# A change to a kernel

A Trainium2 kernel in raw Bass. Each change is traced through the code before it is run; then its result is given, and at the end why.

## The inputs

From the reference program:

~~~python
kernel_name = 'mk_prb_d2_jaxref_r8_58c9eb'
~~~

The reference program's inputs, by name, type and shape:

~~~text
L0_attn_hidden_states: float32 [2, 1024, 128]
L0_attn_q_w: float32 [768, 128]
L0_attn_k_w: float32 [768, 128]
L0_attn_v_w: float32 [192, 128]
L0_attn_a_w: float32 [6, 128]
L0_attn_b_w: float32 [6, 128]
L0_attn_g_w: float32 [192, 128]
L0_attn_o_w: float32 [128, 192]
L0_attn_conv_q_w: float32 [768, 4]
L0_attn_conv_k_w: float32 [768, 4]
L0_attn_conv_v_w: float32 [192, 4]
L0_attn_A_log: float32 [6]
L0_attn_dt_bias: float32 [6]
L0_attn_norm_weight: float32 [192]
L0_ffn_Wqkv: float32 [6, 128, 3072]
L0_ffn_q_scale: float32 [6, 64]
L0_ffn_k_scale: float32 [6, 64]
L0_ffn_Wo: float32 [6, 1024, 128]
L0_ffn_ln_g: float32 [6, 128]
L0_ffn_ln_b: float32 [6, 128]
L0_ffn_W1: float32 [6, 128, 682]
L0_ffn_b1: float32 [6, 682]
L0_ffn_W2: float32 [6, 341, 128]
L0_ffn_b2: float32 [6, 128]
L1_attn_Wq: float32 [128, 128]
L1_attn_bq: float32 [128]
L1_attn_Wk: float32 [128, 128]
L1_attn_bk: float32 [128]
L1_attn_Wv: float32 [128, 128]
L1_attn_bv: float32 [128]
L1_attn_Wo: float32 [128, 128]
L1_attn_bo: float32 [128]
L1_ffn_col_emb: float32 [16, 128]
L1_ffn_gate_w1: float32 [128, 64]
L1_ffn_gate_b1: float32 [64]
L1_ffn_gate_w2: float32 [64, 16]
L1_ffn_gate_b2: float32 [16]
L1_ffn_W_cols: float32 [16, 128, 32]
L1_ffn_b_cols: float32 [16, 32]
L1_ffn_proj_w: float32 [512, 128]
L1_ffn_proj_b: float32 [128]
L1_ffn_ln_g: float32 [128]
L1_ffn_ln_b: float32 [128]
~~~

## The kernel

This version passes the check below. Parts that the changes do not touch are left out, as marked.

~~~python
from contextlib import ExitStack
from dataclasses import dataclass
import numpy as np
import concourse.bass as bass
from concourse import mybir
F32 = mybir.dt.float32
BF16 = mybir.dt.bfloat16
I32 = mybir.dt.int32
ALU = mybir.AluOpType
ACT = mybir.ActivationFunctionType
AX = mybir.AxisListType.X
P = 128
BATCH, SEQ, D = 2, 1024, 128
NT = BATCH * SEQ // P
# ... lines 15 to 17 left out
def buffers(nc, ctx):
    taken = []
    def sb(name, shape, dt=F32):
        return ctx.enter_context(nc.sbuf_tensor(name, shape, dt))
    def ps(name, shape, dt=F32):
        return ctx.enter_context(nc.psum_tensor(name, shape, dt))
    def sem(name):
        taken.append(nc.alloc_semaphore(name))
        return taken[-1]
    def clear():
        if taken:
            nc.clear_and_free_semaphores(taken)
            nc.all_engine_barrier()
    ctx.callback(clear)
    return sb, ps, sem
RSQRT_STEPS = 15
def rsqrt(eng, y, x, tmp, low, shift, done, n, tick):
    def step(ins, k):
        ins.then_inc(done, 1)
        eng.wait_ge(done, n + k)
        eng.sem_inc(tick, 1)
    step(eng.tensor_scalar(x, x, shift, low, ALU.add, ALU.max), 1)
    step(eng.tensor_scalar(y.bitcast(I32), x.bitcast(I32), -0.5, float(0x5F3759DF), ALU.mult, ALU.add), 2)
    step(eng.tensor_scalar(x, x, -0.5, None, ALU.mult), 3)
    for i in range(3):
        step(eng.tensor_tensor(tmp, y, y, ALU.mult), 4 * i + 4)
        step(eng.tensor_tensor(tmp, tmp, x, ALU.mult), 4 * i + 5)
        step(eng.tensor_scalar(tmp, tmp, 1.5, None, ALU.add), 4 * i + 6)
        last = eng.tensor_tensor(y, tmp, y, ALU.mult)
        if i < 2:
            step(last, 4 * i + 7)
    last.then_inc(done, 1)
def normalise(nc, x, xn, xnT, ident, tag, begin_loads):
    GT = 4
    with ExitStack() as ctx:
        sb, ps, sem = buffers(nc, ctx)
        st = sb(tag + "_st", [P, NT, 6])
        mv = sb(tag + "_mv", [P, NT, 2])
        rstd = sb(tag + "_rstd", [P, NT])
        tmp = sb(tag + "_tmp", [P, NT])
        tp = [ps(f"{tag}_tp{i}", [P, GT, P]) for i in range(2)]
        st_rdy, mv_rdy, rs_rdy, xn_rdy, tp_done, xnT_rdy, tick = (sem(f"{tag}_{s}") for s in (
            "st_rdy", "mv_rdy", "rs_rdy", "xn_rdy", "tp_done", "xnT_rdy", "tick"))
        block = ctx.enter_context(nc.Block())
        @block.sync
        def _(sp):
            begin_loads(sp)
        @block.vector
        def _(dve):
            for t in range(NT):
                dve.bn_stats(st[:, t, :], x[:, t, :]).then_inc(st_rdy, 1)
            dve.wait_ge(st_rdy, NT)
            for t in range(NT):
                dve.bn_aggr(mv[:, t, :], st[:, t, :]).then_inc(mv_rdy, 1)
            dve.wait_ge(mv_rdy, NT)
            rsqrt(dve, rstd[:], mv[:, :, 1], tmp[:], 0.0, 1e-5, rs_rdy, 0, tick)
            dve.wait_ge(rs_rdy, RSQRT_STEPS)
            for t in range(NT):
                dve.tensor_scalar(xn[:, t, :], x[:, t, :], mv[:, t, 0:1], rstd[:, t:t + 1], ALU.subtract, ALU.mult).then_inc(xn_rdy, 1)
        @block.tensor
        def _(pe):
            for g in range(NT // GT):
                pe.wait_ge(xn_rdy, GT * g + GT)
                if g >= 2:
                    pe.wait_ge(xnT_rdy, g - 1)
                for k in range(GT):
                    mm = pe.transpose(tp[g % 2][:, k, :], xn[:, GT * g + k, :], ident[:])
                mm.then_inc(tp_done, 1)
        @block.scalar
        def _(act):
            for g in range(NT // GT):
# ... lines 89 to 100 stand in the diff
        rinv = sb("rinv", [P, 2 * GH, NT])
        cleared = sem("cleared")
        with ExitStack() as first:
            xnT = first.enter_context(nc.sbuf_tensor("xnT", [P, BATCH, KCONV - 1 + SEQ], F32))
            wsb, _, wsem = buffers(nc, first)
            w_qkv = wsb("d_w_qkv", [P, 2 * KD + VD])
            w_abg = wsb("d_w_abg", [P, 2 * GH + VD])
# ... lines 108 to 111 left out
            w_ld = wsem("d_w_ld")
            def load_weights(sp):
                for dst, src in ((w_qkv[:], dram["d_w_qkv"]), (w_abg[:], dram["d_w_abg"]), (w_conv[:], dram["d_w_conv"]),
                                 (dt_bias[:], dram["d_dt_bias"].broadcast_to([P, GH])),
                                 (a_log[:], dram["d_a_log"].broadcast_to([P, GH])), (tri[:], dram["d_tri"])):
                    sp.dma_start(dst, src).then_inc(w_ld, 16)
            with nc.Block() as block:
                @block.sync
                def _(sp):
                    load_inputs(sp)
                @block.gpsimd
                def _(pool):
                    pool.memset(xnT[:, :, 0:KCONV - 1], 0.0)
                    pool.memset(vT[:], 0.0).then_inc(cleared, 1)
                    pool.wait_ge(cleared, 1)
            normalise(nc, x, xn, lambda t, n: xnT[:, t // TB, KCONV - 1 + P * (t % TB):KCONV - 1 + P * (t % TB + n)], ident, "n0",
                      load_weights)
# ... lines 129 to 135 stand in the diff
NBLK = 2 * GH + len(VB)
LEVELS = 7
FIRST, LAST = 4, LEVELS - 1
BLK = 1 << FIRST
# ... lines 140 to 145 left out
def delta_inputs(nc, ident, xnT, qT, kT, vT, gate, beta, rinv, decay, weights):
    beta, logdecay = beta
    with ExitStack() as ctx:
        sb, ps, sem = buffers(nc, ctx)
        w_qkv, w_abg, w_conv, dt_bias, a_log, tri, w_ld = weights
# ... lines 151 to 166 left out
        init = sem("d_init")
# ... lines 168 to 185 left out
        tick = {e: sem(f"d_tick_{e}") for e in ("pe", "act", "dve", "pool")}
# ... lines 187 to 194 left out
        block = ctx.enter_context(nc.Block())
# ... lines 196 to 338 left out
        def _(pool):
            pool.wait_ge(ssq_rdy, 1)
            flat = rinv[:].rearrange("p f t -> p (f t)")
            rsqrt(pool, flat, ssq[:], rs_tmp[:], 0.0, 1e-6, rinv_step, 0, tick["pool"])
            pool.wait_ge(rinv_step, RSQRT_STEPS)
            pool.tensor_scalar(rinv[:, 0:GH, :], rinv[:, 0:GH, :], float(HK) ** -0.5, None, ALU.mult).then_inc(rinv_rdy, 1)
            pool.wait_ge(rinv_rdy, 1)
def delta_chunks(nc, spare, ident, identb, kqT, vT, gate, beta, logdecay, rinv, decay, dram):
    with ExitStack() as ctx:
        sb, ps, sem = buffers(nc, ctx)
# ... lines 349 to 397 left out
        TILE = 2 * BLK
        block = ctx.enter_context(nc.Block())
# ... lines 400 to 410 left out
        def heads(bank, n=P, k=HALF, at=0):
# ... lines 412 to 423 left out
        def _(sp):
            sp.dma_start(tri[:], dram["d_tri"]).then_inc(const_ld, 16)
            sp.dma_start(causal[:], dram["d_causal"]).then_inc(const_ld, 16)
            sp.dma_start(blocks[:], dram["d_blocks"][:, FIRST, :]).then_inc(const_ld, 16)
            sp.dma_start(eye[:], dram["ident"][0:BLK, 0:BLK].rearrange("(o i) c -> o i c", o=1).broadcast_to([PROBS, BLK, BLK]))\
              .then_inc(const_ld, 16)
            def blocks_in(m):
                sp.wait_ge(amt_rdy, PAIRS * m + PAIRS)
                if m >= 2:
                    sp.wait_ge(bm_ld, 16 * (m - 1))
                sp.dma_start(rows_of(lower_out[m % 2]), amt[m % AMT][:, :, 0, :]).then_inc(ao_done, 16)
                sp.wait_ge(ao_done, 16 * (m + 1))
                if m >= 2:
                    sp.wait_ge(bx_rdy, m - 1)
                sp.dma_start(bm[m % 2][:], diagonal_of(lower_out[m % 2])).then_inc(bm_ld, 16)
            def inverses_back(m):
                sp.wait_ge(bx_rdy, m + 1)
                if m >= 2:
                    sp.wait_ge(ic_rdy, m - 1)
                for h in range(GH):
                    sp.dma_start(inv16[m % 2][:, h, :], bx[m % 2][P // BLK * h:P // BLK * (h + 1), :, :]).then_inc(inv_ld[m % 2], 16)
            blocks_in(0)
            for m in range(UNITS):
                if has(m + 1):
                    blocks_in(m + 1)
                inverses_back(m)
# ... lines 450 to 785 left out
        def _(pool):
            def block_inverse(m, lo, hi):
# ... lines 788 to 791 left out
                if lo == 0:
                    pool.wait_ge(const_ld, 64)
# ... lines 794 to 803 left out
                if hi == BLK - 1:
                    pool.sem_inc(bx_rdy, 1)
# ... lines 806 to 821 left out
            for s in range(-3, UNITS + 1):
                if has(s - 1):
                    fade_state(s - 1)
                if has(s + 2):
# ... lines 826 to 907 stand in the diff
    causal = np.where(t < r, np.float32(NEG), np.float32(0))
# ... lines 909 to 911 left out
def pack_delta_weights(q_w, k_w, v_w, a_w, b_w, g_w, o_w, conv_q_w, conv_k_w, conv_v_w):
    w_qkv = np.ascontiguousarray(np.concatenate([q_w, k_w, v_w], 0).T)
    w_abg = np.ascontiguousarray(np.concatenate([a_w, b_w, g_w], 0).T)
    conv = np.zeros((NBLK * P, KCONV), np.float32)
    conv[0:2 * KD + VD] = np.concatenate([conv_q_w, conv_k_w, conv_v_w], 0)
    wo = np.zeros((len(VB) * P, D), np.float32)
# ... lines 918 to 920 left out
DEPTH, HEADS, DH, WIN = 6, 16, 64, 32
INNER = HEADS * DH
DFF = int(D * 4 * 2 / 3)
HP = HEADS // 2
NWIN = P // WIN
FB = [(0, 128), (128, 128), (256, DFF - 256)]
# ... lines 927 to 932 left out
NWC = C_B2 + 1
WPARTS = [(0, 1300), (1300, 2600), (2600, 3900), (3900, NWC)]
TILES = DEPTH * NT
GT = 4
GROUPS = TILES // GT
FIRST_SLOT, LAST_SLOT = -3, TILES + 5
RN = 2 * HEADS + GT
NEWTON = 14
def group_at(n, offset):
    k, r = divmod(n - 5 - offset, GT)
    return k if r == 0 and 0 <= k < GROUPS else None
# ... lines 944 to 950 stand in the diff
        wts = [sb(f"l_wts{i}", [P, NWC]) for i in range(2)]
# ... lines 952 to 954 left out
        sq = sb("l_sq", [P, 2, 512])
        ss = [sb(f"l_ss{i}", [P, RN]) for i in range(2)]
# ... lines 957 to 964 left out
        vw = [sb(f"l_vw{i}", [P, NWIN, 512]) for i in range(2)]
        mx = sb("l_mx", [P, HEADS])
        rs = [sb(f"l_rs{i}", [P, HEADS]) for i in range(2)]
        sd = sb("l_sd", [P, HEADS, 2 * WIN])
        pn = [sb(f"l_pn{i}", [P, HP, 2, 2 * WIN]) for i in range(2)]
        pT = sb("l_pT", [P, HP, P])
        oS = sb("l_oS", [P, 2, 512])
        oT = sb("l_oT", [P, HP, P])
        xt = sb("l_xt", [P, GT, D])
        st = sb("l_st", [P, GT, 6])
        mv = sb("l_mv", [P, GT, 2])
# ... lines 976 to 989 stand in the diff
        init = sem("l_init")
        h0_done, h0_rdy = sem("l_h0_done"), sem("l_h0_rdy")
        tab_rdy = sem("l_tab_rdy")
# ... lines 993 to 995 left out
        s_done, mx_rdy, sd_rdy, e_rdy, rs_sum, rs_rdy = (sem("l_" + s) for s in (
            "s_done", "mx_rdy", "sd_rdy", "e_rdy", "rs_sum", "rs_rdy"))
        v_done, v_rdy, vw_rdy = (sem("l_" + s) for s in ("v_done", "v_rdy", "vw_rdy"))
        pT_done, pT_rdy, pv_done, oS_rdy, oT_done, oT_rdy, y_done, h_rdy = (sem("l_" + s) for s in (
            "pT_done", "pT_rdy", "pv_done", "oS_rdy", "oT_done", "oT_rdy", "y_done", "h_rdy"))
        x_done, x_rdy, st_rdy, mv_rdy, var_rdy, xn_rdy, xnT_done, xnT_rdy = (sem("l_" + s) for s in (
# ... lines 1002 to 1006 left out
        block = ctx.enter_context(nc.Block())
        def w_of(m):
            return wts[(m // NT) % 2]
# ... lines 1010 to 1012 left out
        def group_cols(k):
# ... lines 1014 to 1027 stand in the diff
                             dram["l_scales"][layer:layer + 1].broadcast_to([P, 4 * DH])).then_inc(tab_ld[layer % 2], 16)
            def spread_values(m):
# ... lines 1030 to 1033 left out
                else:
                    sp.wait_ge(init, 2)
                for e in range(2):
                    r = DH * e
                    if m % TB:
                        sp.dma_start(vw[p][r:r + WIN, 0, :], vn[1 - p][P - WIN:P, e, :]).then_inc(vw_rdy, 16)
                    sp.dma_start(vw[p][r + WIN:r + DH, 0, :], vn[p][0:WIN, e, :]).then_inc(vw_rdy, 16)
                    sp.dma_start(vw[p][r:r + DH, 2, :], vn[p][WIN:WIN + DH, e, :]).then_inc(vw_rdy, 16)
                    if e == 0:
# ... lines 1043 to 1051 stand in the diff
                weights(1, part)
            for n in range(FIRST_SLOT, LAST_SLOT + 1):
                layer, t = n // NT + 1, n % NT
                if n >= NT and t == 0 and layer < DEPTH:
                    sp.wait_ge(rope_rdy, 4 * n)
                    tables(layer)
                if n >= NT and 6 <= t < 10 and layer < DEPTH:
                    sp.wait_ge(f_done, 4 * (layer - 1))
                    weights(layer, t - 6)
                if has(n + 1):
                    spread_values(n + 1)
        @block.tensor
        def _(pe):
# ... lines 1065 to 1071 stand in the diff
                        pe.wait_ge(f_rdy, k + 1)
                        if k % 2 == 1:
                            pe.wait_ge(side_rdy, k // 2 + 1)
                if i >= 2:
                    pe.wait_ge(sq_rdy, i - 1)
                    pe.wait_ge(rope_rdy, i - 1)
# ... lines 1078 to 1083 stand in the diff
                    elif m == 1:
                        pe.wait_ge(v_rdy, e + 1)
                    pe.matmul(O[e][:], cols(m), w_of(m)[:, C_V + 512 * e:C_V + 512 * e + 512],
# ... lines 1087 to 1092 stand in the diff
                              start=True, stop=False, skip_group_check=True)
            def scores(m, pairs):
# ... lines 1095 to 1109 left out
            def turn_probs(m, half):
                if half == 1:
                    pe.wait_ge(e_rdy, m + 1)
                    if m >= 1:
                        pe.wait_ge(oT_rdy, 2 * m)
# ... lines 1115 to 1177 left out
            def bank_free(n, bank):
                if has(n + 1):
                    pe.wait_ge(v_rdy, 2 * (n + 1) + bank + 1)
                else:
                    pe.wait_ge(oS_rdy, 2 * min(n, TILES) - 1 + bank)
            def group_in(n, k):
                b, c = group_cols(k)
                pe.wait_ge(h_rdy, GT * k + GT)
# ... lines 1186 to 1197 left out
            def gates(k, i):
                c0, cn = FB[i]
                c = C_W1 + DFF + c0
                pe.matmul(O[i % 2][0:cn, :], wts[(k // 4) % 2][:, c:c + cn], xnT[:], start=True, stop=True).then_inc(g_done, 1)
            def linears(k, i):
                c0, cn = FB[i]
                c = C_W1 + c0
                pe.matmul(O[(i + 1) % 2][0:cn, :], wts[(k // 4) % 2][:, c:c + cn], xnT[:], start=True, stop=True).then_inc(a_done, 1)
            def narrow(k):
                pe.wait_ge(u_rdy, 3 * k + 3)
                for f, (c0, cn) in enumerate(FB):
                    last = pe.matmul(O[0][:], wts[(k // 4) % 2][0:cn, C_W2 + D * f:C_W2 + D * f + D], u[0:cn, f, :],
                                     start=(f == 0), stop=(f == len(FB) - 1))
                last.then_inc(f_done, 1)
            def turn_back(n, k):
                pe.wait_ge(f_rdy, k + 1)
                bank_free(n, 1)
# ... lines 1215 to 1227 stand in the diff
                    pe.wait_ge(xnT_rdy, k + 1)
                    for i in range(2):
                        bank_free(n - 1, i)
# ... lines 1231 to 1236 stand in the diff
                    k = group_at(n, 3)
                    pe.wait_ge(gl_rdy, 3 * k + 1)
# ... lines 1239 to 1245 left out
                if has(n):
                    scores(n, range(HP))
                if has(n - 1):
                    turn_probs(n - 1, 1)
# ... lines 1250 to 1255 stand in the diff
                    turn_qk(n + 1, 0)
# ... lines 1257 to 1262 stand in the diff
                    turn_qk(n + 1, 3)
                if group_at(n, 0) is not None:
# ... lines 1265 to 1274 left out
                    linears(k, 2)
                if group_at(n, 4) is not None and group_at(n, 4) >= GROUPS - 4:
# ... lines 1277 to 1282 stand in the diff
        def _(act):
            def square(m, j):
# ... lines 1285 to 1288 left out
                act.activation(sq[:, j % 2, :], A[j % 2][:], ACT.Square).then_inc(sq_rdy, 1)
            def keep_pT(m, half):
# ... lines 1291 to 1293 left out
                act.activation(pT[:, 4 * half:4 * half + 4, :].rearrange("p a q -> p (a q)"), T[half][:], ACT.Copy).then_inc(pT_rdy, 1)
# ... lines 1295 to 1301 left out
            def keep_oT(m):
                if m >= 1:
                    act.wait_ge(y_done, m)
                for half in range(2):
                    act.wait_ge(oT_done, 2 * m + half + 1)
                    act.activation(oT[:, 4 * half:4 * half + 4, :].rearrange("p a q -> p (a q)"), T[half][:], ACT.Copy).then_inc(oT_rdy, 1)
            def keep_qkT(m, c):
# ... lines 1309 to 1319 left out
                act.activation(dst, src, ACT.Copy).then_inc(qkT_rdy, 1)
            def keep_v(m):
# ... lines 1322 to 1325 left out
                for e in range(2):
                    act.wait_ge(v_done, 2 * m + e + 1)
                    act.activation(vn[m % 2][:, e, :], O[e][:], ACT.Copy).then_inc(v_rdy, 1)
            def keep_x(k):
                act.wait_ge(x_done, k + 1)
                act.wait_ge(xn_rdy, k)
                act.activation(xt[:].rearrange("p a d -> p (a d)"), O[0][:], ACT.Copy).then_inc(x_rdy, 1)
            def keep_norm(k):
# ... lines 1334 to 1336 left out
                act.activation(xnT[:], O[0][:], ACT.Identity, scale=w[:, C_LN:C_LN + 1], bias=w[:, C_LN + 1:C_LN + 2]).then_inc(xnT_rdy, 1)
# ... lines 1338 to 1344 left out
            def gelu(k, i):
                cn = FB[i][1]
                act.wait_ge(g_done, 3 * k + i + 1)
                act.wait_ge(u_rdy, 3 * k)
                act.activation(gl[0:cn, i, :], O[i % 2][0:cn, :], ACT.Gelu,
                               bias=wts[(k // 4) % 2][0:cn, C_B1 + i:C_B1 + i + 1]).then_inc(gl_rdy, 1)
            banks = (T[0], T[1], O[0], O[1])
            for g in range(4):
# ... lines 1353 to 1364 stand in the diff
                    keep_pT(n - 1, 1)
# ... lines 1366 to 1371 stand in the diff
                    normed(n, group_at(n, 2))
                if has(n + 1):
                    keep_qkT(n + 1, 0)
# ... lines 1375 to 1380 stand in the diff
                    keep_qkT(n + 1, 3)
                if group_at(n, 0) is not None:
                    keep_x(group_at(n, 0))
                if group_at(n, 2) is not None:
                    k = group_at(n, 2)
                    if k % 4 == 0:
                        act.wait_ge(w_ld[(k // 4) % 2], w_need(k // 4))
# ... lines 1388 to 1393 stand in the diff
        def _(dve):
            def rope(m, j):
                i, p, t = 4 * m + j, m % 2, m % TB
# ... lines 1397 to 1403 stand in the diff
                    dve.wait_ge(qk_rdy, 4 * (m - 2) + j + 1)
                dve.tensor_tensor(rot_a[p][:, j, :].rearrange("p (a d) -> p a d", d=DH), src.rearrange("p (a d) -> p a d", d=DH),
                                  table[:, a, t:t + 1, :].to_broadcast([P, 8, DH]), ALU.mult)
# ... lines 1407 to 1409 left out
                sins = table[:, a + 1, t:t + 1, :].rearrange("p a (e d) -> p a e d", e=2)
# ... lines 1411 to 1416 left out
            def soft_shift(m):
                dve.wait_ge(s_done, m + 1)
                dve.tensor_reduce(mx[:], S[:], AX, ALU.max).then_inc(mx_rdy, 1)
# ... lines 1420 to 1424 left out
            def sums(m):
# ... lines 1426 to 1429 left out
                dve.reciprocal(rs[m % 2][:], rs[m % 2][:]).then_inc(rs_rdy, 1)
            def keep_outputs(m):
                dve.wait_ge(pv_done, m + 1)
                dve.wait_ge(rs_rdy, m + 1)
# ... lines 1434 to 1465 left out
            def product(k, i):
                cn = FB[i][1]
# ... lines 1468 to 1470 left out
                dve.scalar_tensor_tensor(u[0:cn, i, :], O[(i + 1) % 2][0:cn, :], wts[(k // 4) % 2][0:cn, C_B1 + 3 + i:C_B1 + 4 + i],
                                         gl[0:cn, i, :], ALU.add, ALU.mult).then_inc(u_rdy, 1)
            def feed_back(k):
# ... lines 1474 to 1489 left out
                else:
                    dve.scalar_tensor_tensor(H[up, b, c:c + 512], O[0][up, :], b2[up], H[up, b, c:c + 512], ALU.add, ALU.add)
                    dve.scalar_tensor_tensor(H[low, b, c + 1:c + 513], O[0][low, :], b2[low], H[low, b, c + 1:c + 513],
                                             ALU.add, ALU.add).then_inc(f_rdy, 1)
            def result(k):
# ... lines 1495 to 1515 stand in the diff
                if group_at(n, 1) is not None:
# ... lines 1517 to 1528 left out
                if group_at(n, 2) is not None:
# ... lines 1530 to 1535 stand in the diff
                    sums(n)
# ... lines 1537 to 1545 left out
        def _(pool):
# ... lines 1547 to 1568 left out
            def inverse_roots(n, m):
# ... lines 1570 to 1588 left out
                pool.sem_inc(rn_rdy, 1)
            def lone_roots(k):
# ... lines 1591 to 1603 left out
                pool.sem_inc(rn_rdy, 1)
            def table(layer, a):
# ... lines 1606 to 1614 stand in the diff
                    if (n + 1) % 2 == 0:
# ... lines 1616 to 1619 left out
                    inverse_roots(n, n + 2)
# ... lines 1621 to 1627 stand in the diff
    inv_freq = (np.float32(1.0) / np.float32(10000.0) ** (half / np.float32(DH))).astype(np.float32)
# ... lines 1629 to 1639 left out
    first = (np.arange(2)[None, :, None] == 1) & (np.arange(P)[:, None, None] < WIN) & (j < WIN)
    mask = np.where(out | first, np.float32(NEG), np.float32(0))
    return np.ascontiguousarray(tables), np.ascontiguousarray(mask)
def pack_local_weights(Wqkv, q_scale, k_scale, Wo, ln_g, ln_b, W1, b1, W2, b2):
    wts = np.zeros((DEPTH, P, NWC), np.float32)
# ... lines 1645 to 1649 left out
    for f, (c0, cn) in enumerate(FB):
# ... lines 1651 to 1657 left out
AH, AD = 16, D // 16
SPAN = 3 * P
QUADS, GROUP = 4, 4
VW, VS = 32, 16
RING = 3
def windowed_attention(nc, x, xn, xnT, ident, dram, load_mixture):
    with ExitStack() as ctx:
        sb, ps, sem = buffers(nc, ctx)
        w = sb("a_w", [P, 2 * QUADS + 1, D])
        wo = sb("a_wo", [P, D])
# ... lines 1668 to 1676 left out
        pT = [sb(f"a_pT{i}", [P, AH, SPAN]) for i in range(RING)]
# ... lines 1678 to 1701 left out
        block = ctx.enter_context(nc.Block())
# ... lines 1703 to 1713 left out
        def _(sp):
            load_mixture(sp)
# ... lines 1716 to 1831 left out
            def weights(t, h):
                c0, c1 = cols(t)
                if t >= RING:
                    past = t - RING
                    act.wait_ge(pv_done, 2 * (past + near(past)[1]) + (1 if h < AH // 2 else 2))
                act.wait_ge(t_done, AH * t + h + 1)
                act.activation(pT[t % RING][:, h, c0:c1], t_ps[(AH * t + h) % BANKS][:, c0:c1], ACT.Exp).then_inc(p_rdy, 1)
# ... lines 1839 to 1911 left out
        def _(pool):
            pool.memset(v[:], 1.0).then_inc(init, 1)
            pool.wait_ge(w_ld, LOADED)
            pool.tensor_tensor(x[:], x[:], row_b[:, 1:2, :].to_broadcast([P, NT, D]), ALU.add).then_inc(bo_rdy, 1)
            def clear(t, j):
                lo, hi = near(t)
                heads = slice(GROUP * j, GROUP * j + GROUP)
                pool.wait_ge(p_rdy, AH * t + GROUP * j + GROUP)
                if lo == -1:
                    part = pT[t % RING][:, heads, 0:P]
                    last = pool.affine_select(out=part, in_=part, pattern=[[0, GROUP], [1, P]], compare_op=ALU.is_ge, fill=0.0,
                                              base=0, channel_multiplier=-1)
                if hi == 1:
                    part = pT[t % RING][:, heads, 2 * P:3 * P]
                    last = pool.affine_select(out=part, in_=part, pattern=[[0, GROUP], [-1, P]], compare_op=ALU.is_ge, fill=0.0,
                                              base=0, channel_multiplier=1)
                last.then_inc(sel_rdy, 1)
            for t in range(NT):
                for j in range(QUADS):
                    clear(t, j)
# ... lines 1932 to 1962 left out
    sb, ps, sem = buffers(nc, ctx)
# ... lines 1964 to 1980 left out
def column_mixture(nc, x, xn, xnT, ident, dram, mixture):
    with ExitStack() as ctx:
        sb, ps, sem = buffers(nc, ctx)
# ... lines 1984 to 2000 left out
        var, rstd, rtm, shift, magic = (sb("m_" + n, [P, NT]) for n in ("var", "rstd", "rtm", "shift", "magic"))
# ... lines 2002 to 2004 left out
        yp = [ps(f"m_yp{i}", [P, 512]) for i in range(2)]
# ... lines 2006 to 2016 left out
        block = ctx.enter_context(nc.Block())
# ... lines 2018 to 2022 left out
        def _(sp):
            for g in range(NG):
                sp.wait_ge(out_rdy, g + 1)
                sp.dma_start(dram["out"].rearrange("(t p) d -> p t d", p=P)[:, 4 * g:4 * g + 4, :], x[:, 4 * g:4 * g + 4, :])\
                  .then_inc(stored, 16)
            sp.wait_ge(stored, 16 * NG)
        @block.tensor
        def _(pe):
            def project(n, lhs, m, g):
                if n >= 4:
                    pe.wait_ge(g_rdy, n - 3)
                pe.matmul(gp[n % 4][0:m, :], lhs, xnT[:, 512 * g:512 * g + 512], start=True, stop=True).then_inc(g_done, 1)
# ... lines 2035 to 2084 left out
        def _(act):
            act.wait_ge(loaded, LOADED)
            def column(n):
                g, c = (n - NG) // CB, (n - NG) % CB
                act.wait_ge(g_done, n + 1)
                act.activation(cT[:, c, 512 * g:512 * g + 512], gp[n % 4][:], ACT.Gelu, bias=bcol[:, c:c + 1]).then_inc(g_rdy, 1)
            for g in range(NG):
                act.wait_ge(g_done, g + 1)
                act.activation(hT[0:GATE_H, 512 * g:512 * g + 512], gp[g][0:GATE_H, :], ACT.Gelu, bias=bcol[0:GATE_H, CB:CB + 1])\
                   .then_inc(g_rdy, 1)
            for c in range(CB):
                column(NG + c)
            act.wait_ge(embT_done, 1)
            act.activation(embT[:], yp[0][:, 0:NCOL], ACT.Copy).then_inc(embT_rdy, 1)
            for c in range(CB):
                column(NG + CB + c)
            act.wait_ge(step, 1)
            act.activation(sg[:], sg[:], ACT.Exp, scale=-1.0).then_inc(act_step, 1)
            act.wait_ge(step, MIX_EX)
            act.activation(ex[:], ex[:], ACT.Exp).then_inc(act_step, 1)
            for n in range(NG + 2 * CB, NGELU):
                column(n)
            for g in range(NG):
                act.wait_ge(wT_done, g + 1)
                act.activation(wT[:, 512 * g:512 * g + 512], gp[g][:], ACT.Copy).then_inc(wT_rdy, 1)
            for a, (g0, g1) in enumerate(PARTS):
                act.wait_ge(shift_rdy, a + 1)
                for t in range(4 * g0, 4 * g1):
                    act.activation(y[:, t, :], y[:, t, :], ACT.Identity, bias=shift[:, t:t + 1], scale=rstd[:, t:t + 1]).then_inc(z_rdy, 1)
# ... lines 2114 to 2208 left out
        def _(pool):
            pool.wait_ge(ess_rdy, 1)
            rsqrt(pool, ers[:], ess[:], etm[:], 1e-24, 0.0, ers_step, 0, ptick)
            pool.wait_ge(ers_step, RSQRT_STEPS)
            pool.wait_ge(xss_rdy, 2)
            rsqrt(pool, xrs[:], xss[:], xtm[:], 1e-24, 0.0, xrs_step, 0, ptick)
            pool.wait_ge(loaded, LOADED)
            pool.wait_ge(xrs_step, RSQRT_STEPS)
            pool.tensor_tensor(xn[:], xn[:], row(0, NT), ALU.add).then_inc(biased, 1)
            pool.tensor_tensor(x[:], x[:], row(2, NT), ALU.add).then_inc(biased, 1)
# ... lines 2219 to 2226 left out
    block, col = np.arange(P)[:, None] // STRIP, np.arange(P)[:, None] % STRIP
    spread = (NCOL // CB * block + np.arange(P)[None, :] // NNEU == col).astype(np.float32)
    return spread, np.arange(NCOL, 0, -1, dtype=np.float32)[None]
def program(nc, dram):
    with ExitStack() as ctx:
        sb, ps, sem = buffers(nc, ctx)
        x = sb("x", [P, NT, D])
        xn = sb("xn", [P, NT, D])
        ident = sb("ident", [P, P])
        identb = sb("identb", [P, P], BF16)
        loaded = sem("loaded")
        def load_inputs(sp):
            for dst, src in ((x[:], dram["x"].rearrange("(t p) d -> p t d", p=P)), (ident[:], dram["ident"]),
# ... lines 2240 to 2247 stand in the diff
            windowed_attention(nc, x, xn, xnT, ident, dram, mixture.load)
            column_mixture(nc, x, xn, xnT, ident, dram, mixture)
def kernel(L0_attn_hidden_states, L0_attn_q_w, L0_attn_k_w, L0_attn_v_w, L0_attn_a_w, L0_attn_b_w, L0_attn_g_w, L0_attn_o_w,
# ... lines 2251 to 2258 left out
    A = np.ascontiguousarray
    bf16 = ml_dtypes.bfloat16
    w_qkv, w_abg, w_conv, wo = pack_delta_weights(*[A(a) for a in (
# ... lines 2262 to 2264 left out
    l_wts, l_scales = pack_local_weights(*[A(a) for a in (
# ... lines 2266 to 2283 left out
    dram = {k: nc.dram_tensor("in_" + k, a.shape, mybir.dt.from_np(a.dtype), kind="ExternalInput").ap() for k, a in arrays.items()}
    dram["out"] = nc.dram_tensor("result", (BATCH * SEQ, D), F32, kind="ExternalOutput").ap()
# ... lines 2286 to 2288 left out
~~~

## The check

Each version is built for the chip and then run in the instruction-level simulator with its race detector on. The run must end, and the outputs must be finite and agree with the reference within bounds. A version can fail by a data race, a semaphore race, a deadlock, NaN or inf, wrong values, a read of memory that it has not written, or a refusal by the build. The simulator fills memory that was never written with NaN and refuses most reads of bytes that still belong to an earlier tile.

## Change 1, to the kernel above

~~~diff
--- before.py
+++ after.py
@@ -89,12 +89,11 @@
                 act.wait_ge(tp_done, g + 1)
                 act.activation(xnT(GT * g, GT), tp[g % 2][:].rearrange("p t q -> p (t q)"), ACT.Copy).then_inc(xnT_rdy, 1)
             act.wait_ge(xnT_rdy, NT // GT)
-def gated_delta(nc, x, xn, ident, identb, dram, load_inputs):
+def gated_delta(nc, x, xn, gate, ident, identb, dram, load_inputs):
     with ExitStack() as ctx:
         sb, ps, sem = buffers(nc, ctx)
         kqT = sb("kqT", [P, 2, GH, BATCH * SEQ])
         vT = sb("vT", [P, len(VB), BATCH * SEQ])
-        gate = sb("gate", [P, NT, VD])
         beta = sb("beta", [P, NT, GH])
         logdecay = sb("logdecay", [P, NT, GH])
         decay = sb("decay", [P, 3, NT, GH])
@@ -129,7 +128,6 @@
             delta_inputs(nc, ident, xnT, kqT[:, 1], kqT[:, 0], vT, gate, (beta, logdecay), rinv, decay,
                          (w_qkv, w_abg, w_conv, dt_bias, a_log, tri, w_ld))
         delta_chunks(nc, x[:].rearrange("p t d -> p (t d)"), ident, identb, kqT, vT, gate, beta, logdecay, rinv, decay, dram)
-        delta_outputs(nc, x, ident, gate, dram)
 GH, HK, HV, KCONV = 6, 128, 32, 4
 KD, VD = GH * HK, GH * HV
 VB = [(0, 128), (128, VD - 128)]
@@ -826,82 +824,6 @@
                     block_inverse(s + 2, 0, BLK - 1)
                 if has(s - 1):
                     gated(s - 1)
-def delta_outputs(nc, x, ident, og, dram):
-    PAIR, QUAD = 2, 4
-    with ExitStack() as ctx:
-        sb, ps, sem = buffers(nc, ctx)
-        nw = sb("o_nw", [P, len(VB)])
-        wo = sb("o_wo", [P, len(VB), D])
-        sq = [sb(f"o_sq{i}", [P, VD]) for i in range(2)]
-        ms = sb("o_ms", [P, NT])
-        rstd = sb("o_rstd", [P, NT])
-        tmp = sb("o_tmp", [P, NT])
-        oT = [sb(f"o_oT{i}", [P, PAIR, len(VB), P]) for i in range(3)]
-        tp = [ps(f"o_tp{i}", [P, PAIR, len(VB), P]) for i in range(3)]
-        yp = [ps(f"o_yp{i}", [P, QUAD, D]) for i in range(NT // QUAD)]
-        x_ld, w_ld, wo_rdy, ms_rdy, rs_rdy, tp_done, oT_rdy, y_done, x_rdy, tick = (sem("o_" + s) for s in (
-            "x_ld", "w_ld", "wo_rdy", "ms_rdy", "rs_rdy", "tp_done", "oT_rdy", "y_done", "x_rdy", "tick"))
-        block = ctx.enter_context(nc.Block())
-        @block.sync
-        def _(sp):
-            sp.dma_start(wo[:], dram["d_wo"]).then_inc(w_ld, 16)
-            for c, (c0, cn) in enumerate(VB):
-                sp.dma_start(nw[0:cn, c:c + 1], dram["d_nw"][:, c0:c0 + cn].rearrange("o d -> d o")).then_inc(w_ld, 16)
-            sp.dma_start(x[:], dram["x"].rearrange("(t p) d -> p t d", p=P)).then_inc(x_ld, 16)
-        @block.vector
-        def _(dve):
-            for t in range(NT):
-                if t >= 2:
-                    dve.wait_ge(ms_rdy, t - 1)
-                dve.tensor_tensor_reduce(sq[t % 2][:], og[:, t, :], og[:, t, :], 1.0 / VD, 0.0, ALU.mult, ALU.add,
-                                         accum_out=ms[:, t:t + 1]).then_inc(ms_rdy, 1)
-            dve.wait_ge(rs_rdy, RSQRT_STEPS)
-            dve.wait_ge(x_ld, 16)
-            for t in range(NT):
-                dve.wait_ge(y_done, QUAD * (t // QUAD) + QUAD)
-                dve.scalar_tensor_tensor(x[:, t, :], yp[t // QUAD][:, t % QUAD, :], rstd[:, t:t + 1], x[:, t, :], ALU.mult, ALU.add)\
-                   .then_inc(x_rdy, 1)
-            dve.wait_ge(x_rdy, NT)
-        @block.gpsimd
-        def _(pool):
-            pool.wait_ge(w_ld, 16 * (1 + len(VB)))
-            for c, (c0, cn) in enumerate(VB):
-                pool.tensor_scalar(wo[0:cn, c, :], wo[0:cn, c, :], nw[0:cn, c:c + 1], None, ALU.mult).then_inc(wo_rdy, 1)
-            pool.wait_ge(ms_rdy, NT)
-            rsqrt(pool, rstd[:], ms[:], tmp[:], 0.0, 1e-5, rs_rdy, 0, tick)
-        @block.scalar
-        def _(act):
-            for u in range(NT // PAIR):
-                act.wait_ge(tp_done, u + 1)
-                if u >= 3:
-                    act.wait_ge(y_done, PAIR * (u - 2))
-                for c, (c0, cn) in enumerate(VB):
-                    last = act.activation(oT[u % 3][0:cn, :, c, :], tp[u % 3][0:cn, :, c, :], ACT.Copy)
-                last.then_inc(oT_rdy, 1)
-        @block.tensor
-        def _(pe):
-            def turn(u):
-                if u >= 3:
-                    pe.wait_ge(oT_rdy, u - 2)
-                for k in range(PAIR):
-                    for c, (c0, cn) in enumerate(VB):
-                        mm = pe.transpose(tp[u % 3][0:cn, k, c, :], og[:, PAIR * u + k, c0:c0 + cn], ident[:])
-                mm.then_inc(tp_done, 1)
-            def project(u):
-                pe.wait_ge(oT_rdy, u + 1)
-                for k in range(PAIR):
-                    t = PAIR * u + k
-                    for c, (c0, cn) in enumerate(VB):
-                        mm = pe.matmul(yp[t // QUAD][:, t % QUAD, :], oT[u % 3][0:cn, k, c, :], wo[0:cn, c, :], start=(c == 0),
-                                       stop=(c == 1), skip_group_check=True)
-                    mm.then_inc(y_done, 1)
-            turn(0)
-            turn(1)
-            pe.wait_ge(wo_rdy, len(VB))
-            for u in range(NT // PAIR):
-                if u + 2 < NT // PAIR:
-                    turn(u + 2)
-                project(u)
 def delta_constants():
     r, t = np.arange(P)[:, None], np.arange(P)[None, :]
     tri = np.stack([r <= t, r > t, np.ones((P, P), bool)], 1).astype(np.float32)
@@ -944,7 +866,9 @@
 def vw_loads(m):
     return 8 if m % TB else 6
 VW_TOTAL = [sum(vw_loads(i) for i in range(m + 1)) * 16 for m in range(TILES)]
-def local_layers(nc, x, h0, ident, identb, dram):
+PAIR = 2
+OUT_UNITS = NT // PAIR
+def local_layers(nc, x, h0, og, ident, identb, dram):
     with ExitStack() as ctx:
         sb, ps, sem = buffers(nc, ctx)
         H = sb("l_H", [P, BATCH, SEQ + 1])
@@ -976,14 +900,28 @@
         shift = sb("l_shift", [P, GT])
         xn = sb("l_xn", [P, GT, D])
         xnT = sb("l_xnT", [P, 512])
-        gl = sb("l_gl", [P, 3, 512])
-        u = sb("l_u", [P, 3, 512])
+        halves = og[:].rearrange("p t d -> p (t d)")
+        gl = halves[:, 0:3 * 512].rearrange("p (a d) -> p a d", a=3)
+        u = halves[:, 3 * 512:6 * 512].rearrange("p (a d) -> p a d", a=3)
+        o_nw = sb("o_nw", [P, len(VB)])
+        o_ms = sb("o_ms", [P, NT])
+        o_rstd = sb("o_rstd", [P, NT])
+        o_tmp = sb("o_tmp", [P, NT])
+        o_wo = oT[:, 0:len(VB), :]
+        o_sq = [sd[:, 3 * i:3 * i + 3, :].rearrange("p a k -> p (a k)") for i in range(2)]
+        o_oT = [pT[:, 4 * i:4 * i + 4, :].rearrange("p (k c) q -> p k c q", k=PAIR) for i in range(2)]
         edge = sb("l_edge", [P, 1])
         last_h = sb("l_last_h", [P, 512])
         A = [ps(f"l_A{i}", [P, 512]) for i in range(2)]
         S = ps("l_S", [P, HEADS, 2 * WIN])
         T = [ps(f"l_T{i}", [P, 512]) for i in range(2)]
         O = [ps(f"l_O{i}", [P, 512]) for i in range(2)]
+        o_tp = [T[i][:].rearrange("p (k c q) -> p k c q", k=PAIR, c=len(VB)) for i in range(2)]
+        o_yp = [bank.rearrange("p (t d) -> p t d", d=D) for bank in (
+            S[:, 0:HP, :].rearrange("p a k -> p (a k)"), S[:, HP:HEADS, :].rearrange("p a k -> p (a k)"), O[0][:], O[1][:])]
+        (o_ld, x_ld, wo_rdy, ms_rdy, rs_step, o_turned, o_oT_rdy, o_y_done, o_x_rdy, o_tick) = (sem("o_" + n) for n in (
+            "ld", "x_ld", "wo_rdy", "ms_rdy", "rs_step", "turned", "oT_rdy", "y_done", "x_rdy", "tick"))
+        qk_ld = sem("l_qk_ld")
         const_ld = sem("l_const_ld")
         w_ld = [sem(f"l_w_ld{i}") for i in range(2)]
         tab_ld = [sem(f"l_tab_ld{i}") for i in range(2)]
@@ -1014,14 +952,16 @@
             g = k % 4
             return g // 2, 512 * (g % 2)
         def w_need(layer):
-            return 16 * len(WPARTS) * (layer // 2 + 1)
+            return 16 * (len(WPARTS) * (layer // 2 + 1) - (2 if layer % 2 == 0 else 0))
         def has(m):
             return 0 <= m < TILES
         @block.sync
         def _(sp):
             def weights(layer, part):
                 c0, c1 = WPARTS[part]
-                sp.dma_start(wts[layer % 2][:, c0:c1], dram["l_wts"][layer, :, c0:c1]).then_inc(w_ld[layer % 2], 16)
+                early = layer == 0 and part < 2
+                sp.dma_start(wts[layer % 2][:, c0:c1], dram["l_wts"][layer, :, c0:c1])\
+                  .then_inc(qk_ld if early else w_ld[layer % 2], 16)
             def tables(layer):
                 sp.dma_start(tab[layer % 2][:], dram["l_tables"]).then_inc(tab_ld[layer % 2], 16)
                 sp.dma_start(scales[layer % 2][:].rearrange("p a d -> p (a d)"),
@@ -1043,9 +983,15 @@
                         sp.dma_start(vw[p][r:r + DH, 3, :], vn[p][DH:P, e, :]).then_inc(vw_rdy, 16)
                     else:
                         sp.dma_start(vw[p][r:r + DH, 1, :], vn[p][0:DH, e, :]).then_inc(vw_rdy, 16)
-            for part in range(4):
-                weights(0, part)
+            sp.dma_start(o_wo, dram["d_wo"]).then_inc(o_ld, 16)
+            for c, (c0, cn) in enumerate(VB):
+                sp.dma_start(o_nw[0:cn, c:c + 1], dram["d_nw"][:, c0:c0 + cn].rearrange("o d -> d o")).then_inc(o_ld, 16)
+            weights(0, 0)
+            weights(0, 1)
             tables(0)
+            sp.dma_start(x[:], dram["x"].rearrange("(t p) d -> p t d", p=P)).then_inc(x_ld, 16)
+            weights(0, 2)
+            weights(0, 3)
             sp.dma_start(maskb[:], dram["l_mask"]).then_inc(const_ld, 16)
             tables(1)
             for part in range(4):
@@ -1065,7 +1011,9 @@
             def project(m, j):
                 i = 4 * m + j
                 if j == 0:
-                    if m % NT == 0:
+                    if m == 0:
+                        pe.wait_ge(qk_ld, 32)
+                    elif m % NT == 0:
                         pe.wait_ge(w_ld[(m // NT) % 2], w_need(m // NT))
                     if m >= NT:
                         k = m // GT - 4
@@ -1078,6 +1026,9 @@
                 pe.matmul(A[j % 2][:], cols(m), w_of(m)[:, C_QKV + 512 * j:C_QKV + 512 * j + 512],
                           start=True, stop=True).then_inc(pq_done, 1)
             def project_v(m):
+                if m == 0:
+                    pe.wait_ge(w_ld[0], w_need(0))
+                    pe.wait_ge(o_x_rdy, NT)
                 for e in range(2):
                     if m >= 2:
                         pe.wait_ge(oS_rdy, 2 * (m - 2) + e + 1)
@@ -1087,6 +1038,8 @@
                               start=True, stop=True).then_inc(v_done, 1)
             def masks(m):
                 pe.wait_ge(sd_rdy, m)
+                if m == 0:
+                    pe.wait_ge(const_ld, 16)
                 for e in range(2):
                     pe.matmul(S[:, HP * e:HP * e + HP, :], identb[:],
                               maskb[:, (1 if m % TB == 0 else 0):(2 if m % TB == 0 else 1), :].to_broadcast([P, HP, 2 * WIN]),
@@ -1215,13 +1168,33 @@
                 for i in range(GT):
                     last = pe.transpose(O[1][:, P * i:P * i + P], last_h[:, P * i:P * i + P], ident[:])
                 last.then_inc(back_done, 1)
+            def turn_delta(w):
+                if w >= 2:
+                    pe.wait_ge(o_oT_rdy, w - 1)
+                for k in range(PAIR):
+                    for c, (c0, cn) in enumerate(VB):
+                        last = pe.transpose(o_tp[w % 2][0:cn, k, c, :], og[:, PAIR * w + k, c0:c0 + cn], ident[:])
+                last.then_inc(o_turned, 1)
+            def project_delta(w):
+                if w == 0:
+                    pe.wait_ge(wo_rdy, len(VB))
+                pe.wait_ge(o_oT_rdy, w + 1)
+                for k in range(PAIR):
+                    t = PAIR * w + k
+                    for c, (c0, cn) in enumerate(VB):
+                        last = pe.matmul(o_yp[t // GT][:, t % GT, :], o_oT[w % 2][0:cn, k, c, :], o_wo[0:cn, c, :], start=(c == 0),
+                                         stop=(c == 1), skip_group_check=True)
+                last.then_inc(o_y_done, 1)
+                if w + 2 < OUT_UNITS:
+                    turn_delta(w + 2)
             banks = (T[0], T[1], O[0], O[1])
             for g in range(4):
                 for i in range(GT):
                     last = pe.transpose(banks[g][:, P * i:P * i + P], h0[:, GT * g + i, :], ident[:])
                 last.then_inc(h0_done, 1)
             pe.wait_ge(h0_rdy, 9)
-            pe.wait_ge(const_ld, 16)
+            turn_delta(0)
+            turn_delta(1)
             for n in range(FIRST_SLOT, LAST_SLOT + 1):
                 if group_at(n, 3) is not None:
                     k = group_at(n, 3)
@@ -1231,6 +1204,8 @@
                         gates(k, i)
                 if has(n + 2):
                     project(n + 2, 1)
+                if n == -2:
+                    project_delta(2)
                 if has(n):
                     masks(n)
                 if group_at(n, 3) is not None:
@@ -1250,6 +1225,11 @@
                     turn_probs(n - 1, 0)
                 if has(n + 2):
                     project(n + 2, 2)
+                if n == -2:
+                    project_delta(3)
+                elif n == -1:
+                    for w in range(5, OUT_UNITS):
+                        project_delta(w)
                 if has(n - 1):
                     values(n - 1)
                 if has(n + 1):
@@ -1257,6 +1237,8 @@
                     turn_qk(n + 1, 1)
                 if has(n + 2):
                     project(n + 2, 3)
+                if n == -2:
+                    project_delta(4)
                 if has(n + 1):
                     project_v(n + 1)
                     turn_qk(n + 1, 2)
@@ -1277,6 +1259,9 @@
                     turn_back(n, group_at(n, 4))
                 if has(n + 3):
                     project(n + 3, 0)
+                if n == -3:
+                    project_delta(0)
+                    project_delta(1)
                 if has(n - 1):
                     turn_outputs(n - 1)
         @block.scalar
@@ -1353,12 +1338,25 @@
                 b, c = group_cols(g)
                 act.wait_ge(h0_done, g + 1)
                 act.activation(H[0:DH, b, c:c + 512], banks[g][0:DH, :], ACT.Copy).then_inc(h0_rdy, 1)
+            def keep_delta(w):
+                act.wait_ge(o_turned, w + 1)
+                if w >= 2:
+                    act.wait_ge(o_y_done, w - 1)
+                for c, (c0, cn) in enumerate(VB):
+                    last = act.activation(o_oT[w % 2][0:cn, :, c, :], o_tp[w % 2][0:cn, :, c, :], ACT.Copy)
+                last.then_inc(o_oT_rdy, 1)
+            keep_delta(0)
+            keep_delta(1)
             for n in range(FIRST_SLOT, LAST_SLOT + 1):
                 if group_at(n, 3) is not None:
                     for i in range(2):
                         gelu(group_at(n, 3), i)
                 if has(n + 2):
                     square(n + 2, 1)
+                if n == -2:
+                    keep_delta(4)
+                elif n == -1:
+                    keep_delta(7)
                 if group_at(n, 3) is not None:
                     gelu(group_at(n, 3), 2)
                 if has(n - 1):
@@ -1366,6 +1364,8 @@
                     keep_pT(n - 1, 0)
                 if has(n + 2):
                     square(n + 2, 2)
+                if n == -2:
+                    keep_delta(5)
                 if has(n):
                     exps(n)
                 if group_at(n, 2) is not None:
@@ -1375,6 +1375,8 @@
                     keep_qkT(n + 1, 1)
                 if has(n + 2):
                     square(n + 2, 3)
+                if n == -2:
+                    keep_delta(6)
                 if has(n + 1):
                     keep_v(n + 1)
                     keep_qkT(n + 1, 2)
@@ -1388,6 +1390,9 @@
                     keep_norm(k)
                 if has(n + 3):
                     square(n + 3, 0)
+                if n == -3:
+                    keep_delta(2)
+                    keep_delta(3)
                 if has(n - 1):
                     keep_oT(n - 1)
         @block.vector
@@ -1397,7 +1402,9 @@
                 table = tab[(m // NT) % 2]
                 src = A[j % 2][:]
                 a = 2 * (j // 2)
-                if j == 0 and m % NT == 0:
+                if m == 0 and j in (0, 2):
+                    dve.wait_ge(tab_rdy, 2 + j)
+                elif j == 0 and m % NT == 0:
                     dve.wait_ge(tab_rdy, 4 * (m // NT) + 4)
                 dve.wait_ge(sq_rdy, i + 1)
                 if m >= 2:
@@ -1495,21 +1502,29 @@
                 g = k % 4
                 part = x[:, GT * g:GT * g + GT, :].rearrange("p a d -> p (a d)")
                 dve.wait_ge(back_done, k - (GROUPS - 4) + 1)
+                dve.wait_ge(o_x_rdy, NT)
                 dve.tensor_tensor(part, O[1][:], part, ALU.add).then_inc(back_rdy, 1)
-            for p in range(2):
-                dve.memset(ss[p][:], 1.0)
-            dve.memset(vw[0][:], 0.0)
-            dve.memset(vw[1][:], 0.0).then_inc(init, 1)
+            def add_delta(t):
+                dve.wait_ge(o_y_done, GT // PAIR * (t // GT + 1))
+                dve.scalar_tensor_tensor(x[:, t, :], o_yp[t // GT][:, t % GT, :], o_rstd[:, t:t + 1], x[:, t, :], ALU.mult, ALU.add)\
+                   .then_inc(o_x_rdy, 1)
             for b in range(BATCH):
                 last = dve.memset(H[DH:P, b, 0:1], 0.0)
             last.then_inc(h0_rdy, 1)
-            dve.wait_ge(init, 1)
-            dve.sem_inc(init, 1)
+            for p in range(2):
+                dve.memset(ss[p][:], 1.0)
             banks = (T[0], T[1], O[0], O[1])
             for g in range(4):
                 b, c = group_cols(g)
                 dve.wait_ge(h0_done, g + 1)
                 dve.tensor_copy(H[DH:P, b, c + 1:c + 513], banks[g][DH:P, :]).then_inc(h0_rdy, 1)
+            for t in range(NT):
+                if t >= 2:
+                    dve.wait_ge(ms_rdy, t - 1)
+                dve.tensor_tensor_reduce(o_sq[t % 2], og[:, t, :], og[:, t, :], 1.0 / VD, 0.0, ALU.mult, ALU.add,
+                                         accum_out=o_ms[:, t:t + 1]).then_inc(ms_rdy, 1)
+            dve.wait_ge(ms_rdy, NT)
+            rsqrt(dve, o_rstd[:], o_ms[:], o_tmp[:], 0.0, 1e-5, rs_step, 0, o_tick)
             for n in range(FIRST_SLOT, LAST_SLOT + 1):
                 if has(n + 2):
                     rope(n + 2, 0)
@@ -1530,6 +1545,11 @@
                     normed(n, group_at(n, 2))
                 if has(n + 2):
                     rope(n + 2, 2)
+                if n == -1:
+                    dve.wait_ge(x_ld, 16)
+                    dve.wait_ge(rs_step, RSQRT_STEPS)
+                    for t in range(NT):
+                        add_delta(t)
                 if has(n - 1):
                     keep_outputs(n - 1)
                 if has(n):
@@ -1606,9 +1626,16 @@
                 pool.wait_ge(tab_ld[layer % 2], 32 * (layer // 2 + 1))
                 pool.tensor_tensor(tab[layer % 2][:, a, :, :], tab[layer % 2][:, a, :, :],
                                    scales[layer % 2][:, a:a + 1, :].to_broadcast([P, TB, DH]), ALU.mult).then_inc(tab_rdy, 1)
-            for layer in range(2):
-                for a in range(4):
-                    table(layer, a)
+            for p in range(2):
+                last = pool.memset(vw[p][:], 0.0)
+            last.then_inc(init, 1)
+            pool.wait_ge(init, 1)
+            pool.sem_inc(init, 1)
+            pool.wait_ge(o_ld, 16 * (1 + len(VB)))
+            for c, (c0, cn) in enumerate(VB):
+                pool.tensor_scalar(o_wo[0:cn, c, :], o_wo[0:cn, c, :], o_nw[0:cn, c:c + 1], None, ALU.mult).then_inc(wo_rdy, 1)
+            for a in range(4):
+                table(0, a)
             for n in range(FIRST_SLOT, LAST_SLOT + 1):
                 if has(n + 1):
                     scale(n + 1)
@@ -1621,7 +1648,7 @@
                 elif group_at(n, 1) is not None:
                     lone_roots(group_at(n, 1))
                 layer, t = n // NT + 1, n % NT
-                if n >= NT and 2 <= t < 6 and layer < DEPTH:
+                if n >= 0 and 2 <= t < 6 and layer < DEPTH:
                     table(layer, t - 2)
 def local_layer_constants():
     half = np.arange(0, DH, 2, dtype=np.float32)
@@ -2240,8 +2267,10 @@
                              (identb[:], dram["identb"])):
                 sp.dma_start(dst, src).then_inc(loaded, 16)
             sp.wait_ge(loaded, 48)
-        gated_delta(nc, x, xn, ident, identb, dram, load_inputs)
-        local_layers(nc, x, xn, ident, identb, dram)
+        with ExitStack() as first:
+            gate = first.enter_context(nc.sbuf_tensor("gate", [P, NT, VD], F32))
+            gated_delta(nc, x, xn, gate, ident, identb, dram, load_inputs)
+            local_layers(nc, x, xn, gate, ident, identb, dram)
         with ExitStack() as second:
             xnT = second.enter_context(nc.sbuf_tensor("xnT2", [P, NT * P], F32))
             mixture = mixture_weights(nc, second, dram)
~~~

### Trace

1. The diff in order.
- `gated_delta` takes `gate` from `program` and no longer calls `delta_outputs`, which is deleted.
- `local_layers` gains `og`. `gl` and `u` become views of it. `o_wo` lies in `oT`, `o_sq` in `sd`, `o_oT` in `pT`, `o_tp` in T, `o_yp` in S and O. There are ten `o_` semaphores and `qk_ld`.
- `w_need` drops two parts for even layers, and layer 0 parts 0 and 1 count on `qk_ld`.
- SP reloads `x` and loads `d_wo` and `d_nw`.
- PE: waits move in `project`, `project_v` and `masks`; `turn_delta(0)` and `turn_delta(1)` are placed before the slot loop and `project_delta` in slots -3 to -1.
- ACT gains `keep_delta`. DVE gains the squares, the roots and `add_delta`.
- Pool takes the `vw` memsets, the scaling of `o_wo`, and table(1) at n = 2..5.

2. Shapes. `og` is 16*192 = 3072 columns, which is 6*512, so both views fit exactly. `o_sq` is 3*64 = 192 = VD. `o_oT` splits 4 rows into 2x2, each 128 wide. T is 512 = 2*2*128. S[:, 0:8, :] is 512 fp32, one bank, and so is its other half. `o_wo` is two rows of 128 = D. All are slices with a plain split or merge. PSUM stays A 2, S 2, T 2, O 2 = 8 banks. SBUF in `local_layers` loses 12 KiB (`gl`, `u`), gains 12 KiB (`gate`) and 200 bytes. The total cannot be formed from the print.

3. Weights. For layer 0, `w_ld[0]` receives parts 2 and 3 = 32, and `w_need(0)` = 16*(4-2) = 32. Layer 2 gives 32+64 = 96, and `w_need(2)` = 16*(8-2) = 96. Layer 4 gives 160 on both sides. Odd layers are unchanged. `qk_ld` is waited at its full 32. Do parts 0 and 1 (columns below 2600) hold q and k, 2048 columns? The offsets C_QKV and C_V are left out; the printed order of use suits a layout that starts with them.

4. Initial fill. H gets 1 memset + 4 ACT + 4 DVE increments = 9, matched by `pe.wait_ge(h0_rdy, 9)`. Is the `ss` memset, without an increment of its own, covered? DVE is strict FIFO and later waits `ms_rdy` 16 before any rope; Pool reads `ss` only after later DVE increments. `vw` is cleared on Pool, `init` goes to 1 and then 2 by the same engine, and SP's `sp.wait_ge(init, 2)` precedes the first spread. The increment sits on the second memset, and each Q7 core does its shares in order, so the first is finished too.

5. Roots. `tensor_tensor_reduce` for t >= 2 waits t-1, so reuse of `o_sq[t % 2]` is ordered. `dve.wait_ge(ms_rdy, NT)` precedes `rsqrt`. Its increments are 3 + 4 + 4 + 4 = 15 = RSQRT_STEPS, waited before `add_delta`. Arguments 0.0 and 1e-5 are low and shift, as in the removed call.

6. PE and ACT interleave, first trips. `turn_delta(0)`, `(1)` follow h0, so T is free. ACT runs keep(0), keep(1) after its H copies. At n=-3 PE runs project(0,0), then pd(0), needing `wo_rdy` 2 and `o_oT_rdy` 1, then turn(2), needing 1, then pd(1) and turn(3). ACT: square(0,0), keep(2) needing turned 3 and y_done 1, keep(3) needing 4 and 2. Nothing circular. `wo_rdy` comes from Pool after `o_ld` 48: three DMAs of 16.

7. Slot -2. PE: project(0,1), pd(2)+turn(4), project(0,2), pd(3)+turn(5), project(0,3), pd(4)+turn(6). ACT: square(0,1), keep(4), square(0,2), keep(5), square(0,3), keep(6). pd(4) needs `o_oT_rdy` 5, given by keep(4), which needs turned 5 from pd(2). project(0,2) needs sq 1 and rope 1; rope(0,0) waits `tab_rdy` 2, from table(0,0), table(0,1). Rope(0,2) waits 4. DVE is past its roots, which need nothing from PE beyond h0. It closes.

8. Slot -1, the tightest. PE: project(1,1), project(1,2) needing rope 5, then pd(5)+turn(7), pd(6), pd(7). ACT: square(1,1), then keep(7) needing turned 8; turn(7) needs `o_oT_rdy` 6, already there. pd(7) gets 8. Then ACT goes on to square(1,2). DVE reaches rope(1,2) with sq 7, then `add_delta` up to `o_y_done` 8 = GT // PAIR * 4. PE next does turn_qk(0,0), turn_qk(0,1), project(1,3) (rope 6, already done) and project_v(0) waiting `o_x_rdy` 16. No wait there points back to PE.

9. Bank reuse. Could masks(0) overwrite S before DVE has read it, since `sd_rdy` 0 passes at once? It comes at n=0, after project_v(0) took `o_x_rdy` 16, so S and O are both drained. `add_delta(t)` waits until all units of its bank are written (2, 4, 6, 8), so PE never writes a bank being read. T before turn_qk: pd(7) waited `o_oT_rdy` 8, so both T banks are read. The bank choice in turn_qk is left out; `bank_free` names only v and output reads for O, which speaks for T.

10. Accumulation. Each tile's pair c=0, c=1 in `o_yp` is issued back to back before the next start in that bank. The Trainium skill's PSUM page says that start clears bits, not data, so earlier finished tiles survive.

11. SBUF aliases. `o_oT[w % 2]` rewritten by keep(w) waits `o_y_done` w-1, i.e. pd(w-2) has read it. pT is rewritten by keep_pT(0) at n=1 and `oT` by keep_oT(0) at n=1, both behind PE counts later than pd(7). sd is rewritten by DVE after `ms_rdy` 16. `gl` is first written at n=8 behind `g_done`; PE read `og` last in turn(7) and DVE before slot -3. Both are ordered.

12. Tables. Layer 1 moves to n=2..5, raising `tab_rdy` to 8; rope(16,0) at n=14 waits 8. Tables(2) waits `rope_rdy` 64. `maskb` keeps its wait in masks(0), its first reader.

13. x. The reload follows `delta_chunks`, whose context ends in a barrier; DVE waits `x_ld` 16. `result` waits `o_x_rdy` 16. `h0` is `xn`, a different tensor. Every new DMA count is waited in full, so the clears are safe.

14. Weighing. No fault was found. The riskiest new access is masks(0) and project_v(0) over S and O, closed by `pe.wait_ge(o_x_rdy, NT)`. Remaining doubt lies in the hidden weight offsets and turn_qk's banks. The forecast is a pass.

Verdict before the run: it passes the check (chance of passing: 85 in 100).

### Result

The version passed the check.

## Why change 1 passed

A near version failed with a data race:

~~~text
PsumBankConflict: PSUM bank conflict (core 0): DVE READ(l_O1) and the earlier PE WRITE(l_O1) both use PSUM bank 7, partitions 0-31, and nothing orders them: the earlier instruction is PE instruction #2833 and engine DVE is only synchronized with PE instructions through #2830.
Prior Instruction I-8184 :  PE Matmult out=[dt.float32@l_O1_set+384:[[512, 128], [1, 128]]] in=[dt.float32@l_oT_set:[[1024, 128], [1, 128]], dt.float32@l_pT_set+768:[[1024, 128], [1, 128]]] start_tensor_calc=True stop_tensor_calc=False tile_size=(128, 128) tile_position=(0, 0) 
[cut]
~~~

From that version to this one:

~~~diff
--- before.py
+++ after.py
@@ -1506,5 +1506,5 @@
                 dve.tensor_tensor(part, O[1][:], part, ALU.add).then_inc(back_rdy, 1)
             def add_delta(t):
-                dve.wait_ge(o_y_done, t // PAIR + 1)
+                dve.wait_ge(o_y_done, GT // PAIR * (t // GT + 1))
                 dve.scalar_tensor_tensor(x[:, t, :], o_yp[t // GT][:, t % GT, :], o_rstd[:, t:t + 1], x[:, t, :], ALU.mult, ALU.add)\
                    .then_inc(o_x_rdy, 1)
~~~

The easiest place to break is the bank shared by PE and DVE in the delta output. `o_yp` puts four tiles in each bank, and `project_delta` increments `o_y_done` once for two tiles. DVE must therefore not read a tile until both units of its bank are finished. The line that ensures this is `dve.wait_ge(o_y_done, GT // PAIR * (t // GT + 1))`, which gives 2, 4, 6 and 8.

The near version waited for `t // PAIR + 1`, the unit of the tile alone. For tiles 12 and 13 that is 7, while unit 7 (tiles 14 and 15) still writes `l_O1`. The message fits: the PE write at `l_O1_set+384` with `stop_tensor_calc=False` is tile 15, c = 0, and its `l_pT_set+768` is the row that unit 7 reads. DVE is synchronized through #2830, likely the last matmul of unit 6, and #2833 is the third of unit 7. The reader is likely tile 12 or 13. The columns are disjoint, but the message objects to the bank, and the Trainium skill's PSUM page likewise says to guard by bank and quadrant, not by address. The removed `delta_outputs` kept the same rule with `QUAD * (t // QUAD) + QUAD`.

In the other direction, `pe.wait_ge(o_x_rdy, NT)` in `project_v` keeps PE off S and O until DVE has read every tile.

On a chip. No chip run of this version is shown, and a pass in the simulator leaves that open.

The trace in hindsight. The forecast was right. Step 9 decided it: it recounted the waits as 2, 4, 6, 8 and concluded that PE never writes a bank being read, exactly the point on which the near version failed. Step 14 ranked the later reuse of S and O as the riskiest access instead; that guards the opposite direction. Step 3 rested on left-out weight offsets and step 9 on the left-out bank choice in `turn_qk`; the pass settles both for the simulator. The SBUF total that step 2 could not form also fitted.

To carry over. When several output tiles share one PSUM bank and the same quadrants, and another engine drains them while the projection still runs without waiting for the drain, check that the drain waits for the last write to the whole bank, not only for its own tile's unit.
